# A change to a kernel

A Trainium2 kernel in Tile for eight cores. Each change is traced through the code before it is run; then its result is given, and at the end why.

## The inputs

From the reference program:

~~~python
kernel_name = 'mk_flamingo_gated_d2_seqx_r8_33f818'
~~~

The reference program's inputs, by name, type and shape, before any split over the cores:

~~~text
x: bfloat16 [64, 64, 128]
ctx_1024: bfloat16 [64, 64, 128]
g_xattn: bfloat16 [2]
g_ffn: bfloat16 [2]
L0_xattn_Wg: bfloat16 [128, 8]
L0_xattn_bg: bfloat16 [8]
L0_xattn_W1: bfloat16 [8, 128, 512]
L0_xattn_b1: bfloat16 [8, 512]
L0_xattn_W2: bfloat16 [8, 512, 128]
L0_xattn_b2: bfloat16 [8, 128]
L0_ffn_gate_w: bfloat16 [32, 128]
L0_ffn_gate_bias: bfloat16 [32]
L0_ffn_w_gate: bfloat16 [32, 64, 128]
L0_ffn_w_up: bfloat16 [32, 64, 128]
L0_ffn_w_down: bfloat16 [32, 128, 64]
L0_ffn_sh_gate: bfloat16 [128, 128]
L0_ffn_sh_up: bfloat16 [128, 128]
L0_ffn_sh_down: bfloat16 [128, 128]
L1_xattn_W_Q: bfloat16 [128, 128]
L1_xattn_b_Q: bfloat16 [128]
L1_xattn_W_K: bfloat16 [128, 128]
L1_xattn_b_K: bfloat16 [128]
L1_xattn_W_V: bfloat16 [128, 128]
L1_xattn_b_V: bfloat16 [128]
L1_xattn_W_O: bfloat16 [128, 128]
L1_xattn_b_O: bfloat16 [128]
L1_ffn_W1: bfloat16 [512, 128]
L1_ffn_b1: bfloat16 [512]
L1_ffn_W2: bfloat16 [128, 512]
L1_ffn_b2: bfloat16 [128]
~~~

## The kernel

This version passes the check below.

~~~python
import contextlib
import concourse.bass as bass
import concourse.tile as tile
from concourse import mybir
from concourse.kernels.custom_comms.mesh import tile_mesh_allgather_device
BF = mybir.dt.bfloat16
HF = mybir.dt.float16
F32 = mybir.dt.float32
ALU = mybir.AluOpType
ACT = mybir.ActivationFunctionType
AX = mybir.AxisListType
GROUPS = [list(range(8))]
BIG = 3.0e38
NH = 2
TH = 2
HT = 256
NB = 4
class Engine:
    def __init__(self, sched, name, eng):
        self.sched, self.name, self.eng = sched, name, eng
    def __getattr__(self, method):
        def call(*args, **kw):
            self.sched.add(self.name, getattr(self.eng, method), method, args, kw)
        return call
class Schedule:
    LAT = {"PE": 200, "DVE": 110, "ACT": 120, "POOL": 90, "SP": 60}
    SELF = {"PE": 0, "DVE": 127, "ACT": 110, "POOL": 101, "SP": 0}
    def __init__(self):
        self.ops, self.hist, self.cold = [], {}, True
    @staticmethod
    def box(ap):
        p0, n = ap.start_partition(), ap.partition_size()
        it = mybir.dt.size(ap.dtype)
        row = 1
        for d in ap.tensor.shape[1:]:
            row *= d
        row *= mybir.dt.size(ap.tensor.dtype)
        lo = (ap.offset * it) % row
        hi = lo + it
        pst, pn = ap.ap[0]
        for st, k in ap.ap[1:]:
            hi += st * (k - 1) * it
        return p0, p0 + max(1, (pst * it * (pn - 1)) // row + 1), lo, hi
    def cost(self, eng, method, kw, aps):
        outs = [a for a in aps if a is not None]
        cols = max(a.free_size() for a in outs)
        if eng == "PE":
            n = kw["out"].free_size()
            return max(n * (0.83 if self.cold else 0.515), 27)
        if eng == "DVE":
            if method == "memset":
                return 10 + cols * 0.27
            if method == "reciprocal":
                return 64 + cols * 6.3
            if method == "max":
                return 70 + cols
            if method == "bn_aggr":
                return 75
            two = all(mybir.dt.size(a.dtype) == 2 and "ps" not in a.tensor.name for a in outs)
            return 64 + cols * (0.53 if two and method in ("tensor_tensor", "tensor_copy", "tensor_scalar") else 1.04)
        if eng == "ACT":
            return 97 + cols * 0.745
        if eng == "POOL":
            if method == "tensor_tensor":
                return 664 if kw.get("op") == ALU.pow else 30 + cols * 2.1
            return 60 + cols * 1.0
        return 60
    def add(self, eng, fn, method, args, kw):
        w, r = [], []
        if method == "memset":
            w.append(args[0])
        for k, v in kw.items():
            if hasattr(v, "start_partition") or hasattr(v, "tensor"):
                (w if k in ("out", "accum_out") else r).append(v)
        dma = method == "dma_start"
        acc = method == "matmul" and not kw["start"]
        op = dict(eng=eng, fn=fn, args=args, kw=kw, i=len(self.ops), pred={}, dma=0)
        if dma:
            src, dst = kw["in_"], kw["out"]
            nb = 1
            for d in dst.shape:
                nb *= d
            nb *= 2
            run = src.ap[-1][1] * 2 if src.ap[-1][0] == 1 else 2
            op["dma"] = max(60, nb / (330.0 if run >= 512 else 180.0))
            op["dur"] = 60
            r = []
        else:
            op["dur"] = self.cost(eng, method, kw, w + r)
        me = []
        for ap, wr in [(a, False) for a in r] + [(a, True) for a in w]:
            b = self.box(ap)
            if method == "matmul" and wr and kw["start"]:
                b = (b[0] // 32 * 32, -(-b[1] // 32) * 32, 0, 1 << 20)
            me.append((ap.tensor.name, b, wr, acc and wr))
        for name, b, wr, ac in me:
            for j, b2, wr2, ac2 in reversed(self.hist.get(name, [])):
                if (wr or wr2) and not (ac and ac2) and b[0] < b2[1] and b2[0] < b[1] and b[2] < b2[3] and b2[2] < b[3]:
                    op["pred"][j] = True
        for name, b, wr, ac in me:
            self.hist.setdefault(name, []).append((op["i"], b, wr, ac))
        self.ops.append(op)
    def lat(self, a, b):
        if a["dma"]:
            return 1150
        return self.SELF[a["eng"]] if a["eng"] == b["eng"] else self.LAT[a["eng"]]
    def run(self):
        ops = self.ops
        succ = [[] for _ in ops]
        for op in ops:
            for j in op["pred"]:
                succ[j].append(op["i"])
        prio = [0.0] * len(ops)
        for op in reversed(ops):
            i = op["i"]
            d = op["dur"] + op["dma"]
            prio[i] = d + max([prio[k] + self.lat(op, ops[k]) for k in succ[i]], default=0.0)
        left = [len(op["pred"]) for op in ops]
        ready = [0.0] * len(ops)
        free = {e: 0.0 for e in self.SELF}
        avail = {e: [] for e in free}
        for op in ops:
            if not left[op["i"]]:
                avail[op["eng"]].append(op["i"])
        dma_free = 0.0
        order = []
        while len(order) < len(ops):
            best = None
            for e, lst in avail.items():
                if not lst:
                    continue
                t = max(free[e], min(ready[i] for i in lst))
                c = max((i for i in lst if ready[i] <= t), key=lambda i: (ops[i]["dma"] > 0, -i if ops[i]["dma"] else prio[i], -i))
                if best is None or t < best[0]:
                    best = (t, e, c)
            t, e, i = best
            op = ops[i]
            avail[e].remove(i)
            free[e] = t + op["dur"]
            end = free[e]
            if op["dma"]:
                dma_free = max(dma_free, t + 1000) + op["dma"]
                end = dma_free
            op["t"] = t
            order.append(i)
            for k in succ[i]:
                ready[k] = max(ready[k], end + self.lat(op, ops[k]))
                left[k] -= 1
                if not left[k]:
                    avail[ops[k]["eng"]].append(k)
        for i in order:
            ops[i]["fn"](*ops[i]["args"], **ops[i]["kw"])
        return max(free.values())
def input_shard_spec():
    ax = ("core_a", "core_b", "hbm")
    return {"x": (ax, None, None), "ctx_1024": (ax, None, None)}
def kernel(tc, ins, outs):
    nc = tc.nc
    ins = {k: v[tuple(slice(None) for _ in v.shape)] for k, v in ins.items()}
    out = outs[0][:, :, :]
    with contextlib.ExitStack() as st:
        cst = st.enter_context(tc.sbuf_pool(name="cst", bufs=1))
        pp = st.enter_context(tc.psum_pool(name="pp", bufs=1))
        banks = [pp.tile([128, 512], F32, name="ps%d" % i, tag="ps%d" % i) for i in range(8)]
        turn = {}
        def bank(group, dt):
            k = turn.get(group, 0)
            turn[group] = k + 1
            b = banks[group[k % len(group)]]
            return b[:] if dt == F32 else b[:].bitcast(dt)
        def big(dt=F32):
            return bank((0, 1, 2, 3, 4), dt)
        bigt = big
        def sm(dt=F32):
            return bank((5,), dt)
        def ya():
            return bank((6, 7), F32)
        def yacc():
            return ya()[:, 0:HT].rearrange("p (t d) -> p t d", d=128)
        def c(shape, dt, name):
            return cst.tile(shape, dt, name=name, tag=name)
        works = {}
        def w(shape, dt, name, bufs=2):
            k = turn.get(name, 0)
            turn[name] = k + 1
            key = "%s_%d" % (name, k % bufs)
            if key not in works:
                works[key] = c(shape, dt, key)
            return works[key]
        sch = Schedule()
        V, S, G, PE, SP = [Engine(sch, n, e) for n, e in (("DVE", nc.vector), ("ACT", nc.scalar), ("POOL", nc.gpsimd), ("PE", nc.tensor), ("SP", nc.sync))]
        man = contextlib.ExitStack()
        man.enter_context(tc.manual_schedule(engines=None))
        ctx_s = c([128, NH, TH, 128], BF, "ctx_s")
        SP.dma_start(out=ctx_s[:], in_=ins["ctx_1024"].rearrange("b s d -> (b s) d").rearrange("(h p t) d -> p h t d", h=NH, t=TH))
        x_s = c([128, NH, TH, 128], BF, "x_s")
        SP.dma_start(out=x_s[:], in_=ins["x"].rearrange("b s d -> (b s) d").rearrange("(h p t) d -> p h t d", h=NH, t=TH))
        wg_s = c([128, 8], BF, "wg_s")
        S.dma_start(out=wg_s[:], in_=ins["L0_xattn_Wg"])
        brow = c([1, 4, 128], BF, "brow")
        S.dma_start(out=brow[0:1, 0, 0:8], in_=ins["L0_xattn_bg"].unsqueeze(0))
        w1 = c([128, 8, 512], BF, "w1")
        w1p = c([128, 8, 512], HF, "w1p")
        for g in range(4):
            SP.dma_start(out=w1[:, 2 * g:2 * g + 2, :], in_=ins["L0_xattn_W1"][2 * g:2 * g + 2].rearrange("e d f -> d e f"))
        G.dma_start(out=w1p[127:128, :, :], in_=ins["L0_xattn_b1"].unsqueeze(0))
        kx = c([128, NH * NB, 2, 2, 64], HF, "kx")
        vb = c([128, 32, 3, 2, 8], HF, "vb")
        oneb = c([128, 3, 2, 8], HF, "oneb")
        selc = c([128, 2, 2], F32, "selc")
        msc = c([128, 4], F32, "msc")
        wke = c([128, 2, 4, 2, 16], BF, "wke")
        wqe = c([128, 2, 4, 2, 16], BF, "wqe")
        bke = c([1, 2, 4, 2, 16], BF, "bke")
        bqe = c([1, 2, 4, 2, 16], BF, "bqe")
        nmx = [c([128, 2, 4, 32], HF, "nmx%d" % h) for h in range(NH)]
        onesl = c([1, 512], BF, "onesl")
        onesrow = c([1, 128], BF, "onesrow")
        def make_identity_(t):
            V.memset(t[:], 0.0)
            G.affine_select(out=t[:], in_=t[:], compare_op=ALU.not_equal, fill=1.0, base=0, pattern=[[-1, 128]], channel_multiplier=1)
        dummy = c([128, 2], F32, "dummy")
        V.memset(dummy[:], 0.0)
        warm = c([128, 512], HF, "warm")
        V.memset(warm[:].bitcast(F32), 0.0)
        V.memset(onesrow[:], 1.0)
        V.memset(onesl[:], 1.0)
        V.memset(bke[:], 0.0)
        V.memset(bqe[:], 0.0)
        S.activation(out=dummy[:, 1:2], in_=dummy[:, 0:1], func=ACT.Exp)
        ident = c([128, 128], BF, "ident")
        make_identity_(ident)
        tm = c([128, 128], BF, "tm")
        G.affine_select(out=tm[:], in_=ident[:], compare_op=ALU.not_equal, fill=-1.0, base=-127, pattern=[[0, 128]], channel_multiplier=1)
        identh = c([128, 128], HF, "identh")
        make_identity_(identh)
        mhalf = c([128, TH], F32, "mhalf")
        V.memset(mhalf[:], -0.5)
        m8b = c([128, NH * TH, 8], F32, "m8b")
        V.memset(m8b[:], BIG)
        g8b = [c([128, TH, 8], F32, "g8b%d" % h) for h in range(NH)]
        for h in range(NH):
            V.memset(g8b[h][:], BIG)
        b2r = c([128, 128], BF, "b2r")
        V.memset(b2r[:], 0.0)
        g_s = c([128, 4], BF, "g_s")
        S.dma_start(out=g_s[:, 0:2], in_=ins["g_xattn"].partition_broadcast(128))
        S.dma_start(out=g_s[:, 2:4], in_=ins["g_ffn"].partition_broadcast(128))
        w2 = c([128, 32, 128], BF, "w2")
        w2v = ins["L0_xattn_W2"].rearrange("e f d -> (e f) d").rearrange("(p c) d -> p c d", c=32)
        SP.dma_start(out=w2[:, 0:8, :], in_=w2v[:, 0:8, :])
        SP.dma_start(out=w2[:, 8:32, :], in_=w2v[:, 8:32, :])
        SP.dma_start(out=b2r[0:128:16, :], in_=ins["L0_xattn_b2"])
        gw_s = c([32, 128], BF, "gw_s")
        SP.dma_start(out=gw_s[:], in_=ins["L0_ffn_gate_w"])
        gb_s = c([128, 32], BF, "gb_s")
        SP.dma_start(out=gb_s[:], in_=ins["L0_ffn_gate_bias"].partition_broadcast(128))
        wgn = c([128, 17, 128], BF, "wgn")
        wun = c([128, 17, 128], BF, "wun")
        wdn = c([128, 2048], BF, "wdn")
        wdsn = c([128, 128], BF, "wdsn")
        SP.dma_start(out=wgn[:, 0:16, :], in_=ins["L0_ffn_w_gate"].rearrange("e i d -> (e i) d").rearrange("(p c) d -> p c d", c=16))
        SP.dma_start(out=wun[:, 0:16, :], in_=ins["L0_ffn_w_up"].rearrange("e i d -> (e i) d").rearrange("(p c) d -> p c d", c=16))
        SP.dma_start(out=wgn[:, 16, :], in_=ins["L0_ffn_sh_gate"])
        SP.dma_start(out=wun[:, 16, :], in_=ins["L0_ffn_sh_up"])
        SP.dma_start(out=wdsn[:], in_=ins["L0_ffn_sh_down"])
        f1n = c([128, 512], BF, "f1n")
        SP.dma_start(out=f1n[:], in_=ins["L1_ffn_W1"].rearrange("(p c) d -> p (c d)", c=4))
        f2n = c([128, 512], BF, "f2n")
        SP.dma_start(out=f2n[:], in_=ins["L1_ffn_W2"])
        SP.dma_start(out=wdn[:].rearrange("p (e i) -> p e i", i=64), in_=ins["L0_ffn_w_down"].rearrange("e h i -> h e i"))
        wqkvo = c([128, 4, 128], BF, "wqkvo")
        for i, n in enumerate(("W_K", "W_V", "W_Q", "W_O")):
            SP.dma_start(out=wqkvo[:, i, :], in_=ins["L1_xattn_" + n])
        cols = c([128, 8], BF, "cols")
        SP.dma_start(out=brow[0:1, 3, :], in_=ins["L1_xattn_b_V"].unsqueeze(0))
        for be, n in ((bke, "b_K"), (bqe, "b_Q")):
            for e in range(2):
                SP.dma_start(out=be[0:1, e, :, 0, :], in_=ins["L1_xattn_" + n].rearrange("(g e c) -> e g c", g=4, e=2)[e].unsqueeze(0))
        SP.dma_start(out=cols[:, 4:8], in_=ins["L1_ffn_b1"].rearrange("(p c) -> p c", c=4))
        SP.dma_start(out=brow[0:1, 1, :], in_=ins["L1_xattn_b_O"].unsqueeze(0))
        SP.dma_start(out=brow[0:1, 2, :], in_=ins["L1_ffn_b2"].unsqueeze(0))
        ev_dve = lambda o, i: V.tensor_copy(out=o, in_=i)
        ev_act = lambda o, i: S.copy(out=o, in_=i)
        NT = NH * TH
        wps = ya()
        def keep_warm(n):
            for _ in range(n):
                PE.matmul(out=wps[:], lhsT=warm[:, 0:128], rhs=warm[:], start=True, stop=True)
        stp = [c([128, TH, 9], F32, "stp%d" % i) for i in range(4)]
        for q_ in stp:
            V.memset(q_[:], 0.0)
            V.memset(q_[:, :, 8:9], 128.0 * 1e-5)
        lnk = [0]
        def ln_stats(src, pieces=False):
            stt = stp[lnk[0] % 4]
            lnk[0] += 1
            mv = w([128, TH, 2], F32, "bnmv", 3)
            rs = w([128, TH], F32, "bnrs", 3)
            for t in range(TH):
                V.bn_stats(out=stt[:, t, 0:6], in_=src[:, t, :])
            for t in range(TH):
                V.bn_aggr(out=mv[:, t, :], in_=stt[:, t, :])
            G.tensor_tensor(out=rs[:], in0=mv[:, :, 1], in1=mhalf[:], op=ALU.pow)
            return mv, rs
        def ln_norm(src, st_, one=False):
            mv, rs = st_
            xh = w([128, TH, 128], HF, "xh")
            for t in range(TH):
                V.tensor_scalar(out=xh[:, t, :], in0=src[:, t, :], scalar1=mv[:, t, 0:1], scalar2=rs[:, t:t + 1], op0=ALU.subtract, op1=ALU.mult)
            if one:
                V.memset(xh[:, :, 127:128], 1.0)
            return xh
        def tpose(srcs, get=None):
            dt = srcs[0].dtype
            idt = ident if dt == BF else identh
            p = (get or sm)(dt)
            pv = p[:].rearrange("p (n m) -> p n m", m=128)
            k, m = srcs[0].shape
            for i, s_ in enumerate(srcs):
                PE.transpose(out=pv[0:m, i, 0:k], in_=s_, identity=idt[0:k, 0:k])
            return pv[0:m, 0:len(srcs), 0:k]
        def ln_T(xh, get=None):
            return tpose([xh[:, t, :] for t in range(TH)], get)
        def ln_ev(ps, nm, ev):
            xT = w([128, TH, 128], HF, "xT" + nm)
            ev(xT[:], ps)
            return xT[:].rearrange("p t m -> p (t m)")
        ctxT = c([128, NH, TH, 128], BF, "ctxT")
        cps = tpose([ctx_s[:, h, t, :] for h in range(NH) for t in range(TH)])
        ev_act(ctxT[:].rearrange("p h t m -> p (h t) m"), cps)
        keep_warm(3)
        st1 = [ln_stats(x_s[:, h, :, :]) for h in range(NH)]
        lgp = sm()
        lgv = lgp[:, 0:NT * 8].rearrange("p (t e) -> p t e", e=8)
        for t in range(NT):
            PE.matmul(out=lgv[:, t, :], lhsT=ctxT[:, t // TH, t % TH, :], rhs=wg_s[:], start=True, stop=False)
            PE.matmul(out=lgv[:, t, :], lhsT=onesrow[:], rhs=brow[0:1, 0, 0:8], start=False, stop=True)
        xh1 = [None, None]
        xh1[0] = ln_norm(x_s[:, 0, :, :], st1[0], True)
        def fold(e):
            p = big()
            PE.matmul(out=p[:], lhsT=tm[:], rhs=w1[:, e, :], start=True, stop=True)
            ev_act(w1p[0:127, e, :], p[0:127, :])
        lg = c([128, NT, 8], F32, "lg")
        V.tensor_copy(out=lg[:], in_=lgv)
        fold(0)
        m8 = c([128, NT, 8], F32, "m8")
        for t in range(NT):
            V.max(out=m8[:, t, :], in_=lg[:, t, :])
        ex = c([128, NT, 8], F32, "ex")
        V.tensor_tensor(out=ex[:], in0=lg[:], in1=m8[:, :, 0:1].broadcast_to([128, NT, 8]), op=ALU.subtract)
        V.tensor_copy(out=m8b[:, :, 0:2], in_=m8[:, :, 0:2])
        fold(1)
        S.activation(out=ex[:], in_=ex[:], func=ACT.Exp)
        xT1 = [None, None]
        p = ln_T(xh1[0])
        xh1[1] = ln_norm(x_s[:, 1, :, :], st1[1], True)
        lgr = c([128, NT, 8], F32, "lgr")
        for t in range(NT):
            V.match_replace(out=lgr[:, t, :], in_to_replace=m8b[:, t, :], in_values=lg[:, t, :], imm_value=-BIG)
        xT1[0] = ln_ev(p, "1", ev_dve)
        fold(2)
        fold(3)
        msk = c([128, NT, 8], F32, "msk")
        V.tensor_tensor(out=msk[:], in0=lg[:], in1=lgr[:], op=ALU.not_equal)
        p = ln_T(xh1[1])
        V.tensor_tensor(out=msk[:], in0=msk[:], in1=ex[:], op=ALU.mult)
        fold(4)
        s1 = c([128, NT], F32, "s1")
        V.tensor_reduce(out=s1[:], in_=msk[:], axis=AX.X, op=ALU.add)
        V.reciprocal(out=s1[:], in_=s1[:])
        xT1[1] = ln_ev(p, "1", ev_dve)
        V.tensor_tensor(out=msk[:], in0=msk[:], in1=s1[:].unsqueeze(2).broadcast_to([128, NT, 8]), op=ALU.mult)
        c1r = c([128, NT, 8, 16], HF, "c1r")
        V.tensor_copy(out=c1r[:].rearrange("p t e r -> p (t e) r"), in_=msk[:].rearrange("p t e -> p (t e)").unsqueeze(2).broadcast_to([128, NT * 8, 16]))
        fold(5)
        fold(6)
        cb1 = c([128, NT, 128], HF, "cb1")
        p = tpose([c1r[:, t, :, :].rearrange("p e r -> p (e r)") for t in range(NT)])
        ev_dve(cb1[:], p)
        fold(7)
        keep_warm(1)
        tg = c([128, 4], F32, "tg")
        G.memset(wke[:], 0.0)
        G.memset(wqe[:], 0.0)
        for h in range(NH):
            G.memset(nmx[h][:], 0.0)
        sv_ = selc[:].rearrange("p e h -> p (e h)")
        G.tensor_tensor(out=sv_, in0=ident[:, 16:20], in1=ident[:, 52:56], op=ALU.add)
        G.tensor_tensor(out=sv_, in0=sv_, in1=ident[:, 88:92], op=ALU.add)
        G.tensor_tensor(out=sv_, in0=sv_, in1=ident[:, 124:128], op=ALU.add)
        G.memset(vb[:].rearrange("p a e h d -> p (a e h d)").bitcast(F32), 0.0)
        G.memset(oneb[:], 0.0)
        G.memset(oneb[0:64, 0:3:2, 0, :], 1.0)
        G.memset(oneb[64:128, 0:3:2, 1, :], 1.0)
        w1f = w1p[:].rearrange("p e f -> p (e f)")
        x1 = c([128, NH, TH, 128], F32, "x1")
        def moe1(h, plan):
            yv = yacc()
            cb = cb1[:, h * TH:(h + 1) * TH, :].rearrange("p t m -> p (t m)").unsqueeze(1).broadcast_to([128, 2, HT])
            pend = []
            def second():
                q, hs = pend.pop(0)
                for f in range(2):
                    for t in range(TH):
                        PE.matmul(out=yv[:, t, :], lhsT=hs[:, f, t * 128:(t + 1) * 128], rhs=w2[:, 2 * q + f, :], start=False,
                                  stop=(q == 15 and f == 1), skip_group_check=True)
            fin = []
            def finish():
                a, b = fin.pop(0)
                V.tensor_tensor(out=a[:], in0=b[:], in1=cb, op=ALU.mult)
            for q in range(16):
                hp = big()
                hv = hp[:].rearrange("p (f t) -> p f t", f=2)
                for f in range(2):
                    PE.matmul(out=hv[:, f, :], lhsT=w1f[:, 2 * q + f::32], rhs=xT1[h], start=True, stop=True)
                if q == 1:
                    for t in range(TH):
                        PE.matmul(out=yv[:, t, :], lhsT=cb1[:, h * TH + t, :], rhs=b2r[:], start=(t == 0), stop=False, skip_group_check=True)
                hs = w([128, 2, HT], HF, "hs", 7)
                old = len(fin)
                if plan[q] == "D":
                    V.scalar_tensor_tensor(out=hs[:], in0=hv, scalar=0.0, in1=cb, op0=ALU.max, op1=ALU.mult)
                else:
                    hr = w([128, 2, HT], HF, "hr", 6)
                    S.activation(out=hr[:], in_=hv, func=ACT.Relu)
                    if plan[q] == "P":
                        G.tensor_tensor(out=hs[:], in0=hr[:], in1=cb, op=ALU.mult)
                    else:
                        fin.append((hs, hr))
                yield
                if old:
                    finish()
                pend.append((q, hs))
                if len(pend) > 4:
                    second()
                yield
            while fin:
                finish()
            while len(pend) > 1:
                second()
                yield
            second()
            for t in range(TH):
                V.scalar_tensor_tensor(out=x1[:, h, t, :], in0=yv[:, t, :], scalar=tg[:, 0:1], in1=x_s[:, h, t, :], op0=ALU.mult, op1=ALU.add)
        x2 = c([128, NH, TH, 128], F32, "x2")
        gwT = c([128, 32], BF, "gwT")
        wgT = c([128, 17, 128], BF, "wgT")
        wuT = c([128, 17, 128], BF, "wuT")
        wdT = c([128, 17, 128], BF, "wdT")
        def prep2():
            S.activation(out=tg[:], in_=g_s[:], func=ACT.Tanh)
            ev_act(gwT[:].unsqueeze(1), tpose([gw_s[:]], bigt))
            yield
            k = 0
            for wn, wT, g0, g1 in ((wgn, wgT, 0, 8), (wun, wuT, 0, 8), (wgn, wgT, 8, 16), (wun, wuT, 8, 16),
                                   (wdn, wdT, 0, 8), (wdn, wdT, 8, 16), (wgn, wgT, 16, 17), (wun, wuT, 16, 17), (wdn, wdT, 16, 17)):
                if wn is wdn:
                    src = [wdsn[:]] if g0 == 16 else [wdn[:, i::16] for i in range(g0, g1)]
                else:
                    src = [wn[:, i, :] for i in range(g0, g1)]
                p = tpose(src, bigt)
                yield
                (ev_dve if k in (0, 2) else ev_act)(wT[:, g0:g1, :], p)
                k += 1
                yield
        def gate2(h, out):
            xv = x1[:, h, :, :]
            st_ = ln_stats(xv)
            yield
            yield
            yield
            yield
            xh = ln_norm(xv, st_)
            yield
            p = ln_T(xh)
            yield
            xT = ln_ev(p, "2", ev_dve)
            yield
            lp = sm()
            lv = lp[:, 0:TH * 32].rearrange("p (t e) -> p t e", e=32)
            for t in range(TH):
                PE.matmul(out=lv[:, t, :], lhsT=xT[:, t * 128:(t + 1) * 128], rhs=gwT[:], start=True, stop=True)
            out.append(xT)
            yield
            sc = w([128, TH, 32], F32, "sc")
            S.activation(out=sc[:], in_=lv, func=ACT.Tanh, scale=0.5)
            yield
            V.tensor_scalar(out=sc[:], in0=sc[:], scalar1=0.5, scalar2=0.5, op0=ALU.mult, op1=ALU.add)
            yield
            sb = w([128, TH, 32], F32, "sb")
            V.tensor_tensor(out=sb[:], in0=sc[:], in1=gb_s[:].unsqueeze(1).broadcast_to([128, TH, 32]), op=ALU.add)
            yield
            sv = sb[:].rearrange("p t (g a b) -> p (t g) a b", a=2, b=2)
            NG = TH * 8
            mx = w([128, NG, 2], F32, "mx")
            mn = w([128, NG, 2], F32, "mn")
            V.tensor_tensor(out=mx[:], in0=sv[:, :, :, 0], in1=sv[:, :, :, 1], op=ALU.max)
            yield
            V.tensor_tensor(out=mn[:], in0=sv[:, :, :, 0], in1=sv[:, :, :, 1], op=ALU.min)
            yield
            t1 = w([128, NG], F32, "t1")
            t2 = w([128, NG], F32, "t2")
            t3 = w([128, NG], F32, "t3")
            gs = w([128, TH, 8], F32, "gs")
            V.tensor_tensor(out=t1[:], in0=mx[:, :, 0], in1=mx[:, :, 1], op=ALU.max)
            yield
            V.tensor_tensor(out=t2[:], in0=mx[:, :, 0], in1=mx[:, :, 1], op=ALU.min)
            yield
            V.tensor_tensor(out=t3[:], in0=mn[:, :, 0], in1=mn[:, :, 1], op=ALU.max)
            yield
            V.tensor_tensor(out=t2[:], in0=t2[:], in1=t3[:], op=ALU.max)
            yield
            V.tensor_tensor(out=gs[:].rearrange("p t g -> p (t g)"), in0=t1[:], in1=t2[:], op=ALU.add)
            yield
            g8 = w([128, TH, 8], F32, "g8")
            gr = w([128, TH, 8], F32, "gr")
            for t in range(TH):
                V.max(out=g8[:, t, :], in_=gs[:, t, :])
                yield
            V.tensor_copy(out=g8b[h][:, :, 0:4], in_=g8[:, :, 0:4])
            yield
            for t in range(TH):
                V.match_replace(out=gr[:, t, :], in_to_replace=g8b[h][:, t, :], in_values=gs[:, t, :], imm_value=-BIG)
                yield
            V.tensor_tensor(out=gr[:], in0=gr[:], in1=gs[:], op=ALU.not_equal)
            yield
            mk = w([128, TH, 32], F32, "mk")
            V.tensor_tensor(out=mk[:].rearrange("p t (g a) -> p (t g) a", a=4), in0=sb[:].rearrange("p t (g a) -> p (t g) a", a=4),
                            in1=gr[:].rearrange("p t g -> p (t g)").unsqueeze(2).broadcast_to([128, NG, 4]), op=ALU.mult)
            yield
            e8 = w([128, TH, 8], F32, "e8")
            er = w([128, TH, 32], F32, "er")
            for t in range(TH):
                V.max(out=e8[:, t, :], in_=mk[:, t, :])
                yield
            for t in range(TH):
                V.match_replace(out=er[:, t, :], in_to_replace=e8[:, t, :], in_values=mk[:, t, :], imm_value=-BIG)
                yield
            V.tensor_tensor(out=er[:], in0=er[:], in1=mk[:], op=ALU.not_equal)
            yield
            V.tensor_tensor(out=er[:], in0=er[:], in1=sc[:], op=ALU.mult)
            yield
            s2 = w([128, TH], F32, "s2")
            V.tensor_reduce(out=s2[:], in_=er[:], axis=AX.X, op=ALU.add)
            yield
            V.tensor_scalar(out=s2[:], in0=s2[:], scalar1=1e-20, scalar2=0.4, op0=ALU.add, op1=ALU.mult)
            yield
            V.reciprocal(out=s2[:], in_=s2[:])
            yield
            V.tensor_tensor(out=er[:], in0=er[:], in1=s2[:].unsqueeze(2).broadcast_to([128, TH, 32]), op=ALU.mult)
            yield
            c2r = w([128, TH, 32, 4], HF, "c2r")
            V.tensor_copy(out=c2r[:].rearrange("p t e r -> p (t e) r"), in_=er[:].rearrange("p t e -> p (t e)").unsqueeze(2).broadcast_to([128, TH * 32, 4]))
            yield
            p = tpose([c2r[:, t, :, :].rearrange("p e r -> p (e r)") for t in range(TH)])
            yield
            yield
            cb2 = w([128, TH, 128], HF, "cb2")
            ev_dve(cb2[:], p)
            out.append(cb2[:].rearrange("p t m -> p (t m)").unsqueeze(1).broadcast_to([128, 2, HT]))
        def moe2(h, xT, cb2, plan, last=None):
            yv = yacc()
            order = [(16, 17)] + [(i, i + 2) for i in range(0, 16, 2)]
            pend = []
            fin = []
            def second():
                oi, c0, n, aw = pend.pop(0)
                for k in range(n):
                    for t in range(TH):
                        PE.matmul(out=yv[:, t, :], lhsT=aw[:, k, t * 128:(t + 1) * 128], rhs=wdT[:, c0 + k, :],
                                  start=(oi == 0 and k == 0 and t == 0), stop=(oi == 8), skip_group_check=True)
            def finish():
                a, b, d = fin.pop(0)
                V.tensor_tensor(out=a[:], in0=b[:], in1=d[:], op=ALU.mult)
            for oi, (c0, c1_) in enumerate(order):
                n = c1_ - c0
                guv = [big()[:].rearrange("p (k t) -> p k t", k=2) for _ in range(2)]
                for i, wT in enumerate((wgT, wuT)):
                    for k in range(n):
                        PE.matmul(out=guv[i][:, k, :], lhsT=wT[:, c0 + k, :], rhs=xT, start=True, stop=True)
                sg = w([128, 2, HT], HF, "sg", 6)
                S.activation(out=sg[:, 0:n, :], in_=guv[0][:, 0:n, :], func=ACT.Silu)
                if oi == 8 and last is not None:
                    last()
                aw = w([128, 2, HT], HF, "aw", 6)
                if c0 == 16:
                    yield
                    V.tensor_tensor(out=aw[:, 0:n, :], in0=guv[1][:, 0:n, :], in1=sg[:, 0:n, :], op=ALU.mult)
                    yield
                else:
                    av = w([128, 2, HT], HF, "av", 6)
                    how = plan[oi - 1]
                    if how != "D":
                        uh = w([128, 2, HT], HF, "uh", 4)
                        S.copy(out=uh[:], in_=guv[1])
                    yield
                    if len(fin) > 1:
                        finish()
                        yield
                    (G if how == "P" else V).tensor_tensor(out=av[:], in0=(guv[1] if how == "D" else uh[:]), in1=cb2, op=ALU.mult)
                    fin.append((aw, av, sg))
                    yield
                pend.append((oi, c0, n, aw))
                if len(pend) > 3:
                    second()
                yield
            while fin:
                finish()
                yield
            while len(pend) > 1:
                second()
            second()
            for t in range(TH):
                V.scalar_tensor_tensor(out=x2[:, h, t, :], in0=yv[:, t, :], scalar=tg[:, 2:3], in1=x1[:, h, t, :], op0=ALU.mult, op1=ALU.add)
        cdup = c([128, 8, 2, TH, 32], BF, "cdup")
        for h in range(NH):
            for t in range(TH):
                G.tensor_copy(out=cdup[:, h * NB:(h + 1) * NB, :, t, :],
                              in_=ctxT[:, h, t, :].rearrange("p (b j) -> p b j", j=32).unsqueeze(2).broadcast_to([128, NB, 2, 32]))
        def prep3a():
            for wt, i in ((wke, 0), (wqe, 2)):
                G.tensor_copy(out=wt[:, :, :, 0, :], in_=wqkvo[:, i, :].rearrange("p (g e c) -> p e g c", g=4, e=2))
            V.tensor_reduce(out=msc[:], in_=ident[:].rearrange("p (g x d) -> p x g d", x=4, d=8), axis=AX.XY, op=ALU.add)
        def prep3():
            cb_ = ctxT[:].rearrange("p h t (b j) -> p h b t j", b=NB)
            for e in range(2):
                kp = big()
                for h in range(NH):
                    PE.matmul(out=kp[:, h * HT:(h + 1) * HT], lhsT=wke[:, e].rearrange("p g z c -> p (g z c)"), rhs=cb_[:, h], start=(h == 0), stop=False, skip_group_check=True)
                PE.matmul(out=kp[:], lhsT=bke[0:1, e].rearrange("p g z c -> p (g z c)"), rhs=onesl[:], start=False, stop=True, skip_group_check=True)
                yield
                yield
                for i in range(2):
                    S.activation(out=kx[:, :, e, i, :], in_=kp[:].rearrange("p (b k) -> p b k", k=64), func=ACT.Identity, scale=msc[:, i:i + 1], bias=selc[:, e, i:i + 1])
                    yield
                    yield
            for b4 in range(2):
                vp = big()
                PE.matmul(out=vp[:], lhsT=onesrow[:], rhs=brow[0:1, 3, :].unsqueeze(1).broadcast_to([1, 4, 128]), start=True, stop=False, skip_group_check=True)
                for b in range(4):
                    bb = b4 * 4 + b
                    PE.matmul(out=vp[:, b * 128:(b + 1) * 128], lhsT=cdup[:, bb].rearrange("p a t j -> p (a t j)"), rhs=wqkvo[:, 1, :],
                              start=False, stop=(b == 3), skip_group_check=True)
                vv = vp[:].rearrange("p (bj e h d) -> p bj e h d", bj=16, e=2, h=2)
                yield
                for hh in range(2):
                    S.copy(out=vb[64 * hh:64 * hh + 64, b4 * 16:(b4 + 1) * 16, 0:3:2, hh, :], in_=vv[64 * hh:64 * hh + 64, :, :, hh, :])
                yield
        x3 = c([128, NH, TH, 128], F32, "x3")
        def attn_q(h, out):
            xv = x2[:, h, :, :]
            qps = ya()
            qpv = qps[:].rearrange("p (e m) -> p e m", e=2)
            for e in range(2):
                PE.matmul(out=qpv[:, e, :], lhsT=bqe[0:1, e].rearrange("p g z c -> p (g z c)"), rhs=onesl[:, 0:HT], start=(e == 0), stop=False, skip_group_check=True)
            st_ = ln_stats(xv)
            yield
            yield
            xh = ln_norm(xv, st_)
            yield
            p = ln_T(xh)
            yield
            xT = ln_ev(p, "3", ev_dve)
            yield
            xb = xT.rearrange("p (t b j) -> p b t j", t=TH, b=NB)
            for e in range(2):
                PE.matmul(out=qpv[:, e, :], lhsT=wqe[:, e].rearrange("p g z c -> p (g z c)"), rhs=xb, start=False, stop=True, skip_group_check=True)
            yield
            q0 = w([128, 2, NB, 64], HF, "q0")
            S.copy(out=q0[:, 0].rearrange("p b q -> p (b q)"), in_=qpv[:, 0])
            V.tensor_copy(out=q0[:, 1].rearrange("p b q -> p (b q)"), in_=qpv[:, 1])
            yield
            nm = w([128, 2, 4, 4], HF, "nm")
            sps = [big() for g in range(4)]
            for e in range(2):
                for b in range(NB):
                    for g in range(4):
                        PE.matmul(out=sps[g][64 * (b % 2):64 * (b % 2) + 64, (2 * (b // 2) + e) * 128:(2 * (b // 2) + e + 1) * 128],
                                  lhsT=q0[32 * g:32 * g + 32, e, b, :], rhs=kx[32 * g:32 * g + 32, h * NB + b, e].rearrange("p i k -> p (i k)"),
                                  start=True, stop=True, skip_group_check=True, tile_position=(32 * g, 64 * (b % 2)))
            yield
            for g in range(4):
                V.tensor_reduce(out=nm[:, :, g, :], in_=sps[g][:].rearrange("p (a x k) -> p a x k", a=2, k=64), axis=AX.X, op=ALU.max, negate=True)
                yield
            V.tensor_copy(out=nmx[h][:, :, :, 16:32], in_=nm[:].rearrange("p a g x -> p a (g x)").unsqueeze(2).broadcast_to([128, 2, 4, 16]))
            yield
            for e in range(2):
                for bp in range(2):
                    PE.matmul(out=qpv[:, e, bp * 128:(bp + 1) * 128], lhsT=nmx[h][:, bp].rearrange("p g x -> p (g x)"), rhs=identh[:],
                              start=False, stop=True, skip_group_check=True)
            yield
            qx = w([128, 2, NB, 64], HF, "qx")
            S.copy(out=qx[:, 0].rearrange("p b q -> p (b q)"), in_=qpv[:, 0])
            (V.tensor_copy if h == 0 else S.copy)(out=qx[:, 1].rearrange("p b q -> p (b q)"), in_=qpv[:, 1])
            out.append(qx)
            yield
        def attn_s(h, qx):
            sps = [big() for g in range(4)]
            spv = [p[:].rearrange("p (a e b q) -> p a e b q", a=2, e=2, b=2) for p in sps]
            for b in range(NB):
                for e in range(2):
                    for g in range(4):
                        PE.matmul(out=spv[g][:, b // 2, e, b % 2, :], lhsT=kx[32 * g:32 * g + 32, h * NB + b, e].rearrange("p i k -> p (i k)"),
                                  rhs=qx[32 * g:32 * g + 32, e, b, :], start=True, stop=True, skip_group_check=True, tile_position=(32 * g, 0))
            yield
            cs = ya()
            cv = cs[:].rearrange("p (s b q) -> p s b q", s=2, b=NB)
            cT = w([128, TH, NB, 32], HF, "cT")
            rc = w([128, HT], F32, "rc")
            pts = [[], []]
            for a in range(2):
                for g in range(4):
                    pT = w([128, 2, 2, 64], HF, "pT", 16)
                    S.activation(out=pT[:], in_=spv[g][:, a], func=ACT.Exp, scale=float(8.0 ** -0.5))
                    pts[a].append(pT)
            yield
            for a in range(2):
                for e in range(2):
                    for g in range(4):
                        PE.matmul(out=cs[32 * g:32 * g + 32, HT + 128 * a:HT + 128 * (a + 1)], lhsT=oneb[:, e:e + 2].rearrange("p e h d -> p (e h d)"),
                                  rhs=pts[a][g][:, e].rearrange("p b q -> p (b q)"), start=(a == 0 and e == 0), stop=(e == 1), skip_group_check=True, tile_position=(0, 32 * g))
                for b in range(2):
                    for e in range(2):
                        for g in range(4):
                            PE.matmul(out=cv[32 * g:32 * g + 32, 0, 2 * a + b, :], lhsT=vb[:, (h * NB + 2 * a + b) * 4 + g, e:e + 2].rearrange("p e h d -> p (e h d)"),
                                      rhs=pts[a][g][:, e, b, :], start=False, stop=(e == 1), skip_group_check=True, tile_position=(0, 32 * g))
                yield
            for a in range(2):
                V.reciprocal(out=rc[:, 128 * a:128 * (a + 1)], in_=cs[:, HT + 128 * a:HT + 128 * (a + 1)])
                V.tensor_tensor(out=cT[:, :, 2 * a:2 * a + 2, :].rearrange("p t b j -> p b t j"), in0=cv[:, 0, 2 * a:2 * a + 2, :].rearrange("p b (t j) -> p b t j", t=TH),
                                in1=rc[:, 128 * a:128 * (a + 1)].rearrange("p (b t j) -> p b t j", b=2, t=TH), op=ALU.mult)
                yield
            ov = sm()
            o2 = ov[:, 0:HT].rearrange("p (t d) -> p t d", t=TH)
            for t in range(TH):
                PE.matmul(out=o2[:, t, :], lhsT=onesrow[:], rhs=brow[0:1, 1, :], start=True, stop=False, skip_group_check=True)
                PE.matmul(out=o2[:, t, :], lhsT=cT[:, t].rearrange("p b j -> p (b j)"), rhs=wqkvo[:, 3, :], start=False, stop=True, skip_group_check=True)
            yield
            for t in range(TH):
                V.scalar_tensor_tensor(out=x3[:, h, t, :], in0=o2[:, t, :], scalar=tg[:, 1:2], in1=x2[:, h, t, :], op0=ALU.mult, op1=ALU.add)
            yield
        f1T = c([128, 4, 128], BF, "f1T")
        f2T = c([128, 4, 128], BF, "f2T")
        def prep4():
            ones_f = c([128, 128], F32, "ones_f")
            G.memset(ones_f[:], 1.0 / 65536.0)
            asum = c([128, 2], F32, "asum")
            for i, src in enumerate((f1n, f2n)):
                ab = w([128, 512], BF, "ab")
                S.activation(out=ab[:], in_=src[:], func=ACT.Abs, accum_out=asum[:, i:i + 1])
                yield
            scp = big()
            PE.matmul(out=scp[:, 0:2], lhsT=ones_f[:], rhs=asum[:], start=True, stop=True)
            yield
            thr = c([128, 4], F32, "thr")
            V.tensor_scalar(out=thr[:, 0:2], in0=scp[:, 0:2], scalar1=1e-8, scalar2=0.5, op0=ALU.max, op1=ALU.mult)
            V.tensor_scalar(out=thr[:, 2:4], in0=scp[:, 0:2], scalar1=1e-8, scalar2=-0.5, op0=ALU.max, op1=ALU.mult)
            fts = []
            for i, src in enumerate((f1n, f2n)):
                neg = w([128, 512], BF, "neg")
                V.tensor_scalar(out=neg[:], in0=src[:], scalar1=thr[:, 2 + i:3 + i], scalar2=None, op0=ALU.is_lt)
                ft = w([128, 512], BF, "ft")
                V.tensor_scalar(out=ft[:], in0=src[:], scalar1=thr[:, i:i + 1], scalar2=None, op0=ALU.is_gt)
                G.tensor_tensor(out=ft[:], in0=ft[:], in1=neg[:], op=ALU.subtract)
                fts.append(ft)
                yield
            yield
            yield
            for i, (ft, dst) in enumerate(((fts[0], f1T), (fts[1], f2T))):
                p = tpose([ft[:, k * 128:(k + 1) * 128] for k in range(4)] if i == 0 else [ft[:, k::4] for k in range(4)], bigt)
                yield
                ev_act(dst[:], p)
        mine = [c([128, TH, 128], BF, "mine%d" % h) for h in range(NH)]
        every = [c([128, 8, TH * 128], BF, "every%d" % h) for h in range(NH)]
        of = out.rearrange("b s d -> (b s) d").rearrange("(r h p t) d -> h r p t d", r=8, h=NH, t=TH)
        def ffn(h):
            xv = x3[:, h, :, :]
            st_ = ln_stats(xv)
            yield
            yield
            xh = ln_norm(xv, st_)
            yield
            p = ln_T(xh)
            yield
            xT = ln_ev(p, "4", ev_dve)
            yield
            gh = w([128, 4, HT], HF, "gh")
            for f in range(4):
                hp = big()
                PE.matmul(out=hp[:, 0:HT], lhsT=f1T[:, f, :], rhs=xT, start=True, stop=True)
                S.activation(out=gh[:, f, :], in_=hp[:, 0:HT], func=ACT.Gelu, bias=cols[:, 4 + f:5 + f])
            ov = yacc()
            for t in range(TH):
                PE.matmul(out=ov[:, t, :], lhsT=onesrow[:], rhs=brow[0:1, 2, :], start=(t == 0), stop=False, skip_group_check=True)
            for f in range(4):
                for t in range(TH):
                    PE.matmul(out=ov[:, t, :], lhsT=gh[:, f, t * 128:(t + 1) * 128], rhs=f2T[:, f, :], start=False, stop=(f == 3), skip_group_check=True)
            yield
            V.scalar_tensor_tensor(out=mine[h][:], in0=ov, scalar=tg[:, 3:4], in1=x3[:, h, :, :], op0=ALU.mult, op1=ALU.add)
        def send(h):
            tile_mesh_allgather_device(tc, every[h][:], mine[h][:].rearrange("p t d -> p (t d)"), "R p f -> S p R f", replica_groups=GROUPS)
            for r in range(8):
                (nc.sync if r % 2 else nc.scalar).dma_start(out=of[h, r], in_=every[h][:, r, :].rearrange("p (t d) -> p t d", t=TH))
        def step(g, n=1):
            for _ in range(n):
                if next(g, "end") == "end":
                    return False
            return True
        def chain(*gs):
            for g in gs:
                yield from g
        def run(*gs):
            for g in gs:
                while step(g):
                    pass
        def weave(main, *sides):
            q = 0
            due = [0.0] * len(sides)
            while step(main):
                for i, (g, q0_, n) in enumerate(sides):
                    if q >= q0_:
                        due[i] += n
                        while due[i] >= 1:
                            step(g)
                            due[i] -= 1
                q += 1
        def late(n, f):
            for _ in range(n):
                yield
            f()
        ax = chain(prep2(), prep4(), prep3())
        weave(moe1(0, "DAPDAPADPADAPADA"), (ax, 5, 0.5), (late(20, prep3a), 0, 1))
        ga, gb = [], []
        g0 = gate2(0, ga)
        weave(moe1(1, "DAPDAPADPADAPADA"), (g0, 0, 1), (ax, 0, 0.7))
        run(g0, ax)
        g1 = gate2(1, gb)
        weave(moe2(0, *ga, plan="PPAPPAPP"), (g1, 0, 1.5))
        run(g1)
        qa, qb = [], []
        a0 = attn_q(0, qa)
        def table(func):
            S.activation(out=dummy[:, 1:2], in_=dummy[:, 0:1], func=func)
        weave(moe2(1, *gb, plan="PAPAPAPA", last=lambda: table(ACT.Exp)), (a0, 0, 0.6))
        run(a0)
        a1 = attn_q(1, qb)
        s0 = attn_s(0, *qa)
        f0 = ffn(0)
        step(a1)
        step(s0, 2)
        step(a1, 5)
        step(s0, 2)
        step(a1, 1)
        step(a1, 1)
        step(a1, 5)
        step(a1, 2)
        s1_ = attn_s(1, *qb)
        step(s1_, 2)
        step(s0, 2)
        step(s0, 2)
        step(s1_, 1)
        step(f0, 1)
        step(s1_, 1)
        step(f0, 2)
        step(s1_, 1)
        step(f0, 1)
        step(s1_, 1)
        step(f0, 1)
        step(s1_, 2)
        step(f0, 1)
        f1 = ffn(1)
        step(f1, 1)
        run(f0)
        run(f1)
        sch.run()
        man.close()
        send(0)
        send(1)
~~~

## The check

Each version is built for the chip and then run in the instruction-level simulator with its race detector on. The run must end, and the outputs must be finite and agree with the reference within bounds. A version can fail by a data race, a semaphore race, a deadlock, NaN or inf, wrong values, a read of memory that it has not written, or a refusal by the build. The simulator fills memory that was never written with NaN and refuses most reads of bytes that still belong to an earlier tile. Tile gives a tile its slot at its first write; tiles of one tag take their slots in the order in which the code first writes them, while other ready work may be reordered; a deadlock over slots is found when the kernel is built. The race detector takes semaphore waits and drains, with what follows from them, as order. Queue order serves between TensorE's matmuls and transposes, except in the row-tile case below; on another engine it does not order a compute instruction's write after an earlier compute instruction's read, whatever the distance. It also counts as data races, when nothing orders them, two engines on one PSUM bank and 32-partition quadrant, reads included; two matmuls from different row tiles of one tiling mode into one bank and quadrant; and two Pool instructions in which different Q7 cores both read or both write the same 16 partitions, the cores being counted from each operand's start partition. A wait on an engine's compute instruction covers its earlier compute instructions. Most reads of SBUF or PSUM bytes last written under another tensor's name are refused, padding included.

## Change 1, to the kernel above

~~~diff
--- before.py
+++ after.py
@@ -23,8 +23,9 @@
             self.sched.add(self.name, getattr(self.eng, method), method, args, kw)
         return call
 class Schedule:
-    LAT = {"PE": 200, "DVE": 110, "ACT": 120, "POOL": 90, "SP": 60}
+    LAT = {"PE": 200, "DVE": 130, "ACT": 140, "POOL": 90, "SP": 60}
     SELF = {"PE": 0, "DVE": 127, "ACT": 110, "POOL": 101, "SP": 0}
+    TABLE = {"Silu": "silu", "Exp": "exp", "Gelu": "gelu"}
     def __init__(self):
         self.ops, self.hist, self.cold = [], {}, True
     @staticmethod
@@ -56,7 +57,7 @@
                 return 70 + cols
             if method == "bn_aggr":
                 return 75
-            two = all(mybir.dt.size(a.dtype) == 2 and "ps" not in a.tensor.name for a in outs)
+            two = all(mybir.dt.size(a.dtype) == 2 for a in outs)
             return 64 + cols * (0.53 if two and method in ("tensor_tensor", "tensor_copy", "tensor_scalar") else 1.04)
         if eng == "ACT":
             return 97 + cols * 0.745
@@ -74,7 +75,8 @@
                 (w if k in ("out", "accum_out") else r).append(v)
         dma = method == "dma_start"
         acc = method == "matmul" and not kw["start"]
-        op = dict(eng=eng, fn=fn, args=args, kw=kw, i=len(self.ops), pred={}, dma=0)
+        table = self.TABLE.get(str(kw.get("func", "")).split(".")[-1]) if eng == "ACT" else None
+        op = dict(table=table, eng=eng, fn=fn, args=args, kw=kw, i=len(self.ops), pred={}, dma=0)
         if dma:
             src, dst = kw["in_"], kw["out"]
             nb = 1
@@ -95,7 +97,8 @@
             me.append((ap.tensor.name, b, wr, acc and wr))
         for name, b, wr, ac in me:
             for j, b2, wr2, ac2 in reversed(self.hist.get(name, [])):
-                if (wr or wr2) and not (ac and ac2) and b[0] < b2[1] and b2[0] < b[1] and b[2] < b2[3] and b2[2] < b[3]:
+                bank = name.startswith("ps") and self.ops[j]["eng"] != eng
+                if (wr or wr2) and not (ac and ac2) and b[0] < b2[1] and b2[0] < b[1] and (bank or (b[2] < b2[3] and b2[2] < b[3])):
                     op["pred"][j] = True
         for name, b, wr, ac in me:
             self.hist.setdefault(name, []).append((op["i"], b, wr, ac))
@@ -122,7 +125,8 @@
         for op in ops:
             if not left[op["i"]]:
                 avail[op["eng"]].append(op["i"])
-        dma_free = 0.0
+        dma_free = hw_free = 0.0
+        table = None
         order = []
         while len(order) < len(ops):
             best = None
@@ -135,11 +139,17 @@
                     best = (t, e, c)
             t, e, i = best
             op = ops[i]
+            if op["table"] and op["table"] != table:
+                table = op["table"]
+                free[e] = t + 1283
+                continue
             avail[e].remove(i)
             free[e] = t + op["dur"]
             end = free[e]
             if op["dma"]:
-                dma_free = max(dma_free, t + 1000) + op["dma"]
+                hw_free = max(hw_free, t) + 360
+                free[e] = hw_free
+                dma_free = max(dma_free, hw_free + 650) + op["dma"]
                 end = dma_free
             op["t"] = t
             order.append(i)
@@ -196,9 +206,9 @@
         x_s = c([128, NH, TH, 128], BF, "x_s")
         SP.dma_start(out=x_s[:], in_=ins["x"].rearrange("b s d -> (b s) d").rearrange("(h p t) d -> p h t d", h=NH, t=TH))
         wg_s = c([128, 8], BF, "wg_s")
-        S.dma_start(out=wg_s[:], in_=ins["L0_xattn_Wg"])
+        SP.dma_start(out=wg_s[:], in_=ins["L0_xattn_Wg"])
         brow = c([1, 4, 128], BF, "brow")
-        S.dma_start(out=brow[0:1, 0, 0:8], in_=ins["L0_xattn_bg"].unsqueeze(0))
+        SP.dma_start(out=brow[0:1, 0, 0:8], in_=ins["L0_xattn_bg"].unsqueeze(0))
         w1 = c([128, 8, 512], BF, "w1")
         w1p = c([128, 8, 512], HF, "w1p")
         for g in range(4):
@@ -244,8 +254,8 @@
         b2r = c([128, 128], BF, "b2r")
         V.memset(b2r[:], 0.0)
         g_s = c([128, 4], BF, "g_s")
-        S.dma_start(out=g_s[:, 0:2], in_=ins["g_xattn"].partition_broadcast(128))
-        S.dma_start(out=g_s[:, 2:4], in_=ins["g_ffn"].partition_broadcast(128))
+        SP.dma_start(out=g_s[:, 0:2], in_=ins["g_xattn"].partition_broadcast(128))
+        SP.dma_start(out=g_s[:, 2:4], in_=ins["g_ffn"].partition_broadcast(128))
         w2 = c([128, 32, 128], BF, "w2")
         w2v = ins["L0_xattn_W2"].rearrange("e f d -> (e f) d").rearrange("(p c) d -> p c d", c=32)
         SP.dma_start(out=w2[:, 0:8, :], in_=w2v[:, 0:8, :])
@@ -450,7 +460,6 @@
         wuT = c([128, 17, 128], BF, "wuT")
         wdT = c([128, 17, 128], BF, "wdT")
         def prep2():
-            S.activation(out=tg[:], in_=g_s[:], func=ACT.Tanh)
             ev_act(gwT[:].unsqueeze(1), tpose([gw_s[:]], bigt))
             yield
             k = 0
@@ -705,8 +714,6 @@
                         PE.matmul(out=spv[g][:, b // 2, e, b % 2, :], lhsT=kx[32 * g:32 * g + 32, h * NB + b, e].rearrange("p i k -> p (i k)"),
                                   rhs=qx[32 * g:32 * g + 32, e, b, :], start=True, stop=True, skip_group_check=True, tile_position=(32 * g, 0))
             yield
-            cs = ya()
-            cv = cs[:].rearrange("p (s b q) -> p s b q", s=2, b=NB)
             cT = w([128, TH, NB, 32], HF, "cT")
             rc = w([128, HT], F32, "rc")
             pts = [[], []]
@@ -716,20 +723,23 @@
                     S.activation(out=pT[:], in_=spv[g][:, a], func=ACT.Exp, scale=float(8.0 ** -0.5))
                     pts[a].append(pT)
             yield
+            css = []
             for a in range(2):
+                cs = big()
+                css.append(cs)
                 for e in range(2):
                     for g in range(4):
-                        PE.matmul(out=cs[32 * g:32 * g + 32, HT + 128 * a:HT + 128 * (a + 1)], lhsT=oneb[:, e:e + 2].rearrange("p e h d -> p (e h d)"),
-                                  rhs=pts[a][g][:, e].rearrange("p b q -> p (b q)"), start=(a == 0 and e == 0), stop=(e == 1), skip_group_check=True, tile_position=(0, 32 * g))
+                        PE.matmul(out=cs[32 * g:32 * g + 32, HT:HT + 128], lhsT=oneb[:, e:e + 2].rearrange("p e h d -> p (e h d)"),
+                                  rhs=pts[a][g][:, e].rearrange("p b q -> p (b q)"), start=(e == 0), stop=(e == 1), skip_group_check=True, tile_position=(0, 32 * g))
                 for b in range(2):
                     for e in range(2):
                         for g in range(4):
-                            PE.matmul(out=cv[32 * g:32 * g + 32, 0, 2 * a + b, :], lhsT=vb[:, (h * NB + 2 * a + b) * 4 + g, e:e + 2].rearrange("p e h d -> p (e h d)"),
+                            PE.matmul(out=cs[32 * g:32 * g + 32, 64 * b:64 * b + 64], lhsT=vb[:, (h * NB + 2 * a + b) * 4 + g, e:e + 2].rearrange("p e h d -> p (e h d)"),
                                       rhs=pts[a][g][:, e, b, :], start=False, stop=(e == 1), skip_group_check=True, tile_position=(0, 32 * g))
                 yield
             for a in range(2):
-                V.reciprocal(out=rc[:, 128 * a:128 * (a + 1)], in_=cs[:, HT + 128 * a:HT + 128 * (a + 1)])
-                V.tensor_tensor(out=cT[:, :, 2 * a:2 * a + 2, :].rearrange("p t b j -> p b t j"), in0=cv[:, 0, 2 * a:2 * a + 2, :].rearrange("p b (t j) -> p b t j", t=TH),
+                V.reciprocal(out=rc[:, 128 * a:128 * (a + 1)], in_=css[a][:, HT:HT + 128])
+                V.tensor_tensor(out=cT[:, :, 2 * a:2 * a + 2, :].rearrange("p t b j -> p b t j"), in0=css[a][:, 0:128].rearrange("p (b t j) -> p b t j", b=2, t=TH),
                                 in1=rc[:, 128 * a:128 * (a + 1)].rearrange("p (b t j) -> p b t j", b=2, t=TH), op=ALU.mult)
                 yield
             ov = sm()
@@ -830,8 +840,11 @@
             for _ in range(n):
                 yield
             f()
+        sch.cold = False
+        def early():
+            S.activation(out=tg[:], in_=g_s[:], func=ACT.Tanh)
         ax = chain(prep2(), prep4(), prep3())
-        weave(moe1(0, "DAPDAPADPADAPADA"), (ax, 5, 0.5), (late(20, prep3a), 0, 1))
+        weave(moe1(0, "DAPDAPADPADAPADA"), (late(6, early), 0, 1), (ax, 5, 0.5), (late(20, prep3a), 0, 1))
         ga, gb = [], []
         g0 = gate2(0, ga)
         weave(moe1(1, "DAPDAPADPADAPADA"), (g0, 0, 1), (ax, 0, 0.7))
@@ -845,6 +858,7 @@
             S.activation(out=dummy[:, 1:2], in_=dummy[:, 0:1], func=func)
         weave(moe2(1, *gb, plan="PAPAPAPA", last=lambda: table(ACT.Exp)), (a0, 0, 0.6))
         run(a0)
+        sch.cold = True
         a1 = attn_q(1, qb)
         s0 = attn_s(0, *qa)
         f0 = ffn(0)
~~~

### Trace

1. Hunks in order.
- `LAT` values and the new `TABLE` dict: scheduler cost only.
- `two = ...`: cost only.
- `table=` in `op`: a new key on each op.
- `bank = name.startswith("ps") and ...`: extra predecessors between engines on one PSUM tensor.
- `run`: table switch with `continue`, plus `hw_free` for DMA.
- Four small DMAs (`wg_s`, `brow`, two on `g_s`) move from the ACT queue to the SP queue.
- The Tanh that writes `tg` leaves `prep2` and goes into `early`.
- `attn_s`: `cs = ya()` (banks 6, 7) becomes one `cs = big()` per `a` (banks 0 to 4), with columns 256:384 for sums and 0:128 for values.
- `sch.cold` is toggled while ops are traced.

2. Does the `continue` loop end? `table = op["table"]; free[e] = t + 1283; continue` removes nothing from `avail`, but on the next pick the same op matches `table` and is issued. A newly ready op of higher priority can displace it, but only finitely many can become ready. The loop advances.

3. Can `bank` drop an edge? The condition becomes `... and (bank or (b[2] < b2[3] and ...))`, which only widens the set. Predecessors always have a smaller index j, so no cycle appears. The costs change the emission order, but that order still respects `pred`.

4. Moved DMAs: SP may issue plain copies, and destinations and sources are unchanged. Their readers are traced afterwards, and the box overlap on `wg_s`, `brow` and `g_s` gives the edges.

5. `tg`: who writes it before its first read? `late(6, early)` is stepped once per main yield of `moe1(0)`, so `f()` runs on the seventh step. Its first reader, `scalar=tg[:, 0:1]`, comes at the end of `moe1(0)`, after 32 or more yields. It is written once, in time.

6. Flags inside one new `cs` bank, a=0. The sum matmul with e=0 has `start=(e == 0)` on partitions 32g..32g+31 and clears the bits of that bank and quadrant; e=1 adds. The value matmuls into columns 0:64 and 64:128 have `start=False`: with e=0 the bits are clear, so they overwrite, and with e=1 they add. The Trainium skill's PSUM page gives exactly this behaviour for disjoint columns after one `first_mm`. A group by itself is sound, and the slices of `css[a]` that are read, 256:384 and 0:128, match.

7. How long must each `cs` live, and who else takes `big()` meanwhile? `bank` is plain rotation: `b = banks[group[k % len(group)]]`, with no check that a holder has finished. Yields of `attn_s`: Y1 scores, Y2 Exps, Y3 cs for a=0, Y4 cs for a=1, Y5 and Y6 the reads, Y7 `o2`, Y8 `x3`. Yields of `attn_q`: 1 stats, 2 empty, 3 norm, 4 transpose, 5 evacuation, 6 `wqe` matmuls, 7 `q0`, 8 scores (four `big()`), 9 to 12 reduces, 13 `nmx`, 14 matmuls, 15 `qx`.

8. The driver by hand, with B the bank that s0's first `big()` gets, modulo 5.
- `step(a1)`: yield 1, no `big()`.
- `step(s0, 2)`: s0 scores in B, B+1, B+2, B+3, read by Exp.
- `step(a1, 5)`: yields 2 to 6, no `big()`.
- `step(s0, 2)`: `css[0]` in B+4, `css[1]` in B+5 = B. Now Y4; neither has been read.
- `step(a1, 1)`: `q0`.
- `step(a1, 1)`: `sps = [big() for g in range(4)]` gives B+1, B+2, B+3 and B+4. The last is the bank of `css[0]`.
- `step(a1, 5)`, `step(a1, 2)`: to yield 15, no `big()`.
- `step(s1_, 2)`: s1's scores take B, B+1, B+2, B+3. The first is the bank of `css[1]`.
- `step(s0, 2)`: only now `V.reciprocal(... in_=css[a][:, HT:HT + 128])` and the multiply are traced.

The phase of B does not matter, as five banks rotate for all. Before the change, `cs` lay in banks 6 and 7, outside this rotation.

9. Does the scheduler save the old contents? `hist` keeps trace order: a1's `start=True` matmuls depend on the earlier `css[0]` matmuls, and the s0 reads depend on a1's and s1's later writes. So the order is enforced and the wrong contents are read deterministically. No race arises from this: the edges exist, and these are one tensor's bytes under one name, all written.

10. Do the overwrites cover what is read? a1's g=3 matmuls write column blocks `(2 * (b // 2) + e) * 128` = 0, 128, 256, 384 on partitions 0:64 and 64:128, so all of B+4. s1's `spv[0]` writes all 512 columns of B on 128 partitions. Both reads see scores only.

11. Finite or not? B+4 holds raw scores from q0. Bank B holds s1's scores after the `nmx` term has subtracted the fp16 row maximum. Columns 256:384 of B are (a=1, e=0, b, q) by 128 partitions (two heads of 64 keys): 256 row maxima, each leaving just the residue of rounding the maximum to fp16, about 2^-12 of the maximum or less. `rc` is F32, so the reciprocal is large but normally finite there. Then `cT` is `HF`: the numerator in columns 0:128 is a shifted score, comparable to the maximum. The quotient passes 65504 when the residue is below about 2^-16 of it, roughly one maximum in sixteen. With 256 per core, several infs in fp16 per core are expected, whatever the weight scale.

12. Where does an inf go? `cT` is `lhsT` of the W_O matmul, so `o2` gets inf or NaN, then `x3[:, 0]`, then `ffn(0)`'s statistics give NaN, and `mine[0]` goes to the output. A residue of exactly zero would give inf in `rc` already.

13. Remaining places. With one `ya()` less per `attn_s`, a0 and a1 still alternate, and `ffn` takes banks whose attn_q use is over. Row tiles: the `cs` matmuls use all 128 rows (a different tiling mode from the 32-row scores), so the one-mode conflict does not apply. Operands stay legal: DVE reads one PSUM input per instruction.

14. Weighing: the rotation of five banks destroys both `css` banks before they are read, on every schedule, so half 0's attention is certainly wrong. The build and the orderings look sound. Dividing by residues near zero into fp16 should overflow, so non-finite values are forecast ahead of merely wrong ones; finite wrong values are the alternative.

Verdict before the run: it produces NaN or inf (chance of passing: 3 in 100).

### Result

The version produced NaN or inf.

~~~text
concourse.bass_interp.WorkerFailure: Worker process crashed during simulation: 1 (exit code 1), 2 (exit code 1), 3 (exit code 1), 4 (exit code 1), 5 (exit code 1), 6 (exit code 1), 7 (exit code 1), 8 (exit code 1)
Worker 1 raised bass_rust.NonfiniteError: the PE array's copy of I-1375's weights has 20 nonfinite elements, 0.1220703125%
(The other workers' errors are in this exception's `raised`, and on stderr.)
~~~

## Trying a fix

Steps 7 to 12 found this: both `css` banks are retaken before their reads. Twenty nonfinite weights, 0.1220703125%, imply 16,384 entries, one 128x128 operand; likely `cT` as `lhsT`. The repair can trace s0's reads before a1's scores; the driver can do it, without spare banks.

~~~diff
--- before.py
+++ after.py
@@ -866,5 +866,5 @@
         step(s0, 2)
         step(a1, 5)
-        step(s0, 2)
+        step(s0, 4)
         step(a1, 1)
         step(a1, 1)
@@ -873,5 +873,4 @@
         s1_ = attn_s(1, *qb)
         step(s1_, 2)
-        step(s0, 2)
         step(s0, 2)
         step(s1_, 1)
~~~

Numbering s0's first `big()` 0, `css` takes 4 and 5, now read before a1 takes 6 to 9. s1's `css`, 14 and 15, are read before `ffn` takes 16. s0 still makes eight steps, and `x3` precedes `ffn(0)`. Bank 5 is read before each reuse. The main risk is an ordering fault in the altered schedule that the overflow hid; `hist` should supply the write-after-read edges. Chance of passing: 88 in 100.

The patched version passed the check.

The pass shows that the outputs are finite and within bounds once s0 takes the steps Y3 to Y6 before a1's scores. It does not show that `cT` held the 20 entries; the patched version was not run on a chip. The patch cures the fault and keeps every part of the change. It gives up an overlap: a1's g=3 scores in bank B+4 and s1's first scores in bank B now wait for s0's normalisation.

## Why change 1 failed

The rule that decides this comes from the code. `bank` hands out `banks[group[k % len(group)]]` in rotation and never checks whether the holder has been read, and `hist` then enforces trace order. In the first kernel `cs = ya()` kept the sums and values in banks 6 and 7, away from the score rotation.

A chip would be harmed too: the emitted order itself reads overwritten banks, so half 0's attention is wrong (not run).

The trace in hindsight. Steps 7 and 8 decided it; their bank and yield counts recount correctly, and the patched version, which alters only the driver, passed.

Step 11 is false in its arithmetic. "about 2^-12 of the maximum or less" should be up to 2^-11, half a unit of an 11-bit significand. "roughly one maximum in sixteen" is then one in 32 to one in 16, taking a numerator the size of the maximum. One `cT[:, t]` draws on 128 of the 256 maxima, so about 4 to 8 infs. If the weights reported by worker 1 were such a `cT[:, t]`, the estimate is low; it rests on a guess at the numerators.

The result settles the doubt between non-finite and finite wrong values. The pass showed no second fault.

To carry over. When a buffer moves into a hand-rotated bank group, count every later call to that group, in driver order, between its write and its last traced read. A dependency tracker working from trace order will enforce an overwrite that comes too early.
